# A change to a kernel

A Trainium2 kernel in raw Bass. Each change is traced through the code before it is run; then its result is given, and at the end why.

## The inputs

From the reference program:

~~~python
kernel_name = 'mk_gps_d1_gnn_r8_08c565'
~~~

The reference program's inputs, by name, type and shape:

~~~text
x: float32 [6250, 256]
src: int32 [100000]
dst: int32 [100000]
edge_attr_64: float32 [100000, 64]
node_vec1: float32 [6250, 1]
L0_gnn_W_self: float32 [256, 256]
L0_gnn_W_func: float32 [256, 256]
L0_gnn_W_att: float32 [1, 576]
L0_mix_Wq: float32 [256, 256]
L0_mix_bq: float32 [256]
L0_mix_Wk: float32 [256, 256]
L0_mix_bk: float32 [256]
L0_mix_Wv: float32 [256, 256]
L0_mix_bv: float32 [256]
L0_mix_Wo: float32 [256, 256]
L0_mix_bo: float32 [256]
L0_mix_W1: float32 [256, 1024]
L0_mix_b1: float32 [1024]
L0_mix_W2: float32 [1024, 256]
L0_mix_b2: float32 [256]
L0_mix_ln1_g: float32 [256]
L0_mix_ln1_b: float32 [256]
L0_mix_ln2_g: float32 [256]
L0_mix_ln2_b: float32 [256]
L0_ffn_router_w1: float32 [256, 128]
L0_ffn_router_b1: float32 [128]
L0_ffn_router_w2: float32 [128, 6]
L0_ffn_router_b2: float32 [6]
L0_ffn_expert_w1: float32 [6, 256, 256]
L0_ffn_expert_b1: float32 [6, 256]
L0_ffn_expert_w2: float32 [6, 256, 256]
L0_ffn_expert_b2: float32 [6, 256]
L0_ffn_expert_w3: float32 [6, 256, 256]
L0_ffn_expert_b3: float32 [6, 256]
~~~

## The kernel

This version passes the check below. Parts that the changes do not touch are left out, as marked.

~~~python
from contextlib import ExitStack
import concourse.bass as bass
from concourse import mybir
F32 = mybir.dt.float32
I32 = mybir.dt.int32
U32 = mybir.dt.uint32
BF16 = mybir.dt.bfloat16
F32R = mybir.dt.float32r
ALU = mybir.AluOpType
ACT = mybir.ActivationFunctionType
AX = mybir.AxisListType
N, D = 6250, 256
E, ED = 100000, 64
R = 125
GROUP = 2 * R
GROUPS = N // GROUP
BLOCKS = N // R
LISTS = E // R
KEYS = 8
STEPS = 850
QS, CS = 85, 10
JH = CS // 2
LROW = CS * R
RUN = 17
# ... lines 25 to 36 stand in the diff
FF = 1024
FC = FF // 128
HEAD = 32
EXPERTS = 6
# ... lines 41 to 47 stand in the diff
LN = 6
CBUF = 4
WIN = BLOCKS + RUN - 1
WINDOW = [(max(0, RUN * k - BLOCKS + 1), min(RUN * k + RUN, LISTS)) for k in range(RUNS)]
CHUNK = 32
PIECES = 4
EDGES = CHUNK // PIECES
ALL_PIECES = LISTS // CHUNK * PIECES
FIRST = 4
PIECE_AT = [None] * FIRST + [2 * p - 43 for p in range(FIRST, 8)] + [8 * p - 86 for p in range(8, ALL_PIECES)]
GIN = [(GROUPS + LN - 1 - k) // LN for k in range(LN)]
KB, PB, KK = 5, 3, (0, 1)
HELD = 4
KEY_GROUPS = list(range(GROUPS - HELD, GROUPS)) + list(range(GROUPS - HELD))
KV = [-36, -36, -35, -34, -33, -32, -31, -28, -25, -22, -19, -16, -12] + [-8 + 7 * i for i in range(GROUPS - 13)]
EVEN = [int(q >= 13) for q in range(GROUPS)]
KIN = [len([q for q in range(HELD, GROUPS) if q % KB == k]) for k in range(KB)]
KV_END = KV[-1] + 7
MIX0, PERIOD = 84, 28
HIDDEN_AT = (25, 26, 27, PERIOD + 2, PERIOD + 3, PERIOD + 4, PERIOD + 6, PERIOD + 7)
DOWN_AT = tuple(PERIOD + z for z in (8, 9, 10, 13, 14, 15, 16, 17))
ROTATION = (0, 1, 3, 4, 5, 6)
INDEX_AT, BLOCKS_AT = 17, 6
PRODUCTS = [(kind, g, j) for i in range(1, GROUPS + 1) for kind, g, j in
            [("func", i - 1, 0), ("func", i - 1, 1)]
            + ([("index", i - INDEX_AT, 0)] if INDEX_AT <= i < INDEX_AT + 4 else [])
            + ([("blocks", 0, 0), ("blocks", 0, 1)] if i == BLOCKS_AT else [])] + [("spread", k, h) for k in range(PART) for h in range(2)]
SLOT = {p: n for n, p in enumerate(PRODUCTS)}
READ_BY = {"func": "scored", "index": "a_done", "blocks": "spread"}
XB = 4
FB = 3
TAB_DVE = dict(lists=1, att=2, tabs=3, blocks=4, bias=5, packed=6)
TAB_PE = dict(counts=1, att=2, blocks=3)
FOUT = [(GROUPS + FB - 1 - k) // FB for k in range(FB)]
TOUT = [(GROUPS + XB - 1 - k) // XB for k in range(XB)]
BIG = 1e30
EPS = 1e-5
ROUND = 12582912.0
T = 128
JT = T // 128
BACK = 6
PACK = 9
EPACK = 7
PARTS = (9, 10, 6)
ROUTE0 = (None, 0, 11)
RANKS_IN = (6, 1, 1)
TURN_IN = (1, 5)
TILES = tuple((2 * GROUP * n + EXPERTS * (T - 1)) // T for n in PARTS)
GROUP0 = tuple(sum(PARTS[:k]) for k in range(len(PARTS)))
TILE0 = tuple(sum(TILES[:k]) for k in range(len(PARTS)))
ALL_TILES = sum(TILES)
SPARE_ROWS = T * (ALL_TILES - TILE0[1])
PART_OF = [k for k, n in enumerate(PARTS) for _ in range(n)]
TPART = [k for k, n in enumerate(TILES) for _ in range(n)]
FILLS = tuple(-(-T * n // (128 * (GROUPS - 1))) for n in TILES)
class Own:
    def __init__(self, eng, sem, per, group):
        self.eng, self.sem, self.per, self.group, self.k = eng, sem, per, group, 0
    def did(self, ins):
        ins.then_inc(self.sem, 1)
        self.k += 1
    def settle(self):
        self.eng.wait_ge(self.sem, self.group * self.per + self.k)
    def end(self):
        assert self.k == self.per, (self.k, self.per)
def freed(eng, sem, count):
    if not (isinstance(count, int) and count <= 0):
        eng.wait_ge(sem, count)
def repeated(eng, n, body, first=0, peeled=1):
    for i in range(first, first + peeled):
        body(i)
    with eng.Fori(first + peeled, n) as i:
        body(i)
def build(nc, x, src, dst, attr, wselfT, wfuncT, wfunc, att_nodes, att_edge, wq, wk, wv, wo, w1, w2,
          bq, b1, bkv, rowvecs, rw1, rb1, rw2, rb2, ew1, ew2, ew3, eb1, eb2, eb3, b2col, out):
    assert STEPS >= LISTS + BLOCKS - 1 and QS * CS == STEPS
    ctx = ExitStack()
    with ctx:
        def sb(name, shape, dt=F32, stack=ctx):
            return stack.enter_context(nc.sbuf_tensor(name, shape, dt))
        sems = {}
        def s(name):
            if name not in sems:
                sems[name] = ctx.enter_context(nc.semaphore(name))
            return sems[name]
# ... lines 133 to 159 left out
        iota_w = sb("iota_w", [RUNS, 1])
# ... lines 161 to 198 left out
        gates = acc[0:RUNS, after_s2 + 140:after_s2 + 140 + (TABLES + 2 + 4) * RUN].rearrange("p (k n) -> p k n", n=RUN)
        dlast = sb("dlast", [LISTS // KEYS, KEYS], I32)
        mark = sb("mark", [RUNS, 1])
        before = sb("before", [TABLES, 1])
# ... lines 203 to 243 left out
        m_z, m_ys, m_yT = w(6, [R, 2, D]), [w(7, [R, 2, D]), m_y2], w(9, [128, 2, GROUP])
# ... lines 245 to 273 left out
        r_cum = wexp[0:R, LATE + 200:LATE + 200 + NB * EXPERTS]
        r_e = wexp[0:R, LATE + 400:LATE + 400 + 4 * EXPERTS].rearrange("p (k n) -> p k n", k=4)
        te_f = wexp[0:1, LATE + 430:LATE + 430 + EPACK * EPACK]
        six = wexp[0:R, LATE + 490:LATE + 490 + EXPERTS]
        tri, ones = wexp[0:R, LATE + 500:LATE + 500 + R], wexp[0:R, LATE + 630:LATE + 630 + R]
        assert 8 * NB <= 200 and NB * EXPERTS <= 200 and LATE + 630 + R <= RING * ROW
        f_s = [wexp[0:R, 2 * ROW * k:2 * ROW * (k + 1)].rearrange("p (j n) -> p j n", j=2) for k in range(FB)]
        wfunc_s = wexp[:, 1600:1600 + 2 * D].rearrange("p (c n) -> p c n", c=2)
        wfuncT_s = wexp[:, 2112:2112 + 2 * ROW].rearrange("p (c n) -> p c n", c=2)
        blk_row = wexp[0:1, 2640:2640 + STEPS].bitcast(I32)
        blk_f = wexp[0:1, 3500:3500 + STEPS]
        blk_s = wexp[0:1, 4360:4360 + GROUPS * PACK]
        assert FB * 2 * ROW <= 1600 and 4360 + GROUPS * PACK <= RING * ROW
        rowt = sb("rowt", [RUN, 2, R + 1])
        ew_w = sb("ew_w", [WIN, 2, R])
        row_of, sel = sb("row_of", [WIN, 2, RUN]), sb("sel", [WIN, 2, RUN])
        ctab = sb("ctab", [1, 2, 2, RUN])
        frel = sb("frel", [R, 2, RUN])
        k_u = sb("k_u", [R, RUN])
        k_e, k_f, k_b = sb("k_e", [RUN, R]), sb("k_f", [RUN, R]), sb("k_b", [RUN, R])
        k_m, k_rows, k_mi = sb("k_m", [1, 2, 1 + RUN]), sb("k_rows", [1, 3, RUN]), sb("k_mi", [RUN, 1])
        k_cm, corr, a_p = sb("k_cm", [R, RUN]), sb("corr", [R, 2, RUN]), sb("a_p", [R, 2, RUN])
        place = ExitStack()
        wq_s = sb("wq_s", [128, 2, D], stack=place)
        wo_s = sb("wo_s", [128, 2, D], stack=place)
        w1_s = sb("w1_s", [128, 2, FF], stack=place)
        w2_s = sb("w2_s", [128, FC, D], stack=place)
        kvbd = sb("kvbd", [128, 2, 128], stack=place)
        ksbd = sb("ksbd", [128, 2, 128], stack=place)
        a_src = sb("a_src", [R, QS, CS], I32, stack=place)
        a_rel = sb("a_rel", [R, QS, CS], stack=place)
        s2_p = sb("s2_p", [R, CS * QS, PART], BF16, stack=place)
        rel_oh = sb("rel_oh", [128, RUN * R + 3], BF16, stack=place)
        onehot = sb("onehot", [R, AHEAD, R], stack=place)
        place.close()
        place = ExitStack()
        g_all = sb("g_all", [128, 19, 2, D], stack=place)
        g_x, g_xT, g_h1 = ([g_all[:, a + k] for k in range(n)] for a, n in ((0, 3), (3, 2), (5, 2)))
        g_h2, g_y = [g_all[:, 7 + k] for k in range(2)], [g_all[:, 9 + k // 2, k % 2] for k in range(4)]
        c_xn, c_x2 = ([w(2 * a, [R, 2, D]), w(2 * a + 1, [R, 2, D])] + [g_all[0:R, 3 + 2 * a + k] for k in range(2)]
                      for a in (1, 2))
        c_xnT = [w(k, [128, 2, GROUP]) for k in range(2)] + [g_all[:, 3 + k].rearrange("p j n -> p (j n)")[:, 0:2 * GROUP]
                                                             .rearrange("p (c n) -> p c n", c=2) for k in range(2)]
        o_in = [g_all[0:R, 11 + k] for k in range(4)]
        b3_bc = g_all[:, 16:19].rearrange("p a j n -> p (a j) n")
        g_tail = wexp[:, LATE + 768:LATE + 768 + 4 * 2 * D].rearrange("p (a j n) -> p a j n", a=4, j=2)
        g_w1, g_w2 = ([g_tail[:, a + k] for k in range(2)] for a in (0, 2))
        place.close()
        sb("loop_end", [128, 2 * D + 2 * D + 2 * FF + FC * D + 2 * 128 * 2])
        bank = [ctx.enter_context(nc.psum_tensor(f"bank{i}", [128, 512], F32)) for i in range(8)]
        def pt(b):
            return bank[b][:, 0:2 * GROUP].rearrange("p (c n) -> p c n", c=2)
        def pr_(b):
            return bank[b][0:R, :].rearrange("p (j n) -> p j n", j=2)
        def ph(b):
            return bank[b][:, :].rearrange("p (c n) -> p c n", c=2)
        def apart(eng, name):
            eng.sem_inc(s(name), 1)
        def blocks_of_part(p):
            return range(2 * GROUP0[p], 2 * (GROUP0[p] + PARTS[p]))
        def after_tile(k):
            p = TPART[k]
            if p == 0:
                return []
            b = blocks_of_part(p - 1)
            if p == 1:
                return [b[j] for j in range(len(b)) if k == TILE0[1] + BACK + 3 + 2 * j]
            z, m = k - TILE0[p] - BACK, TILES[p] - BACK
            return [] if z < 0 else [b[a] for a in range(z * len(b) // m, (z + 1) * len(b) // m)]
        def last_blocks():
            return blocks_of_part(len(PARTS) - 1)
        def group_loads(k):
            return 32 * GIN[k] + 80 * len(range(k, GROUPS, CBUF))
        def block_loads(b):
            return 32 * len(range(2 * PARTS[0] + (b - 2 * PARTS[0]) % 4, b + 1, 4))
        def scattered(t):
            return 16 * len(range(TILE0[1] + (t - TILE0[1]) % 4, t + 1, 4))
        assert TILES[1] > BACK + 1 + 4 * PARTS[0] and TILES[2] - BACK >= 2 * PARTS[1]
        block = ctx.enter_context(nc.Block())
        LOADS_MIX, LOADS_LATE, CONSTS = 20, 3 * EXPERTS, 18
# ... lines 354 to 360 stand in the diff
            return [(q, j) for q in range(GROUPS) for j in range(2) if KV[q] + EVEN[q] * j == n]
        def kv_read_at(n):
            return [(q, j) for q in range(GROUPS) for j in range(2) if KV[q] + EVEN[q] * (j + 1) == n]
        def kv_sum_at(n):
            return [(q, j) for q in range(GROUPS) for j in range(2) if (KV[q] + 4 + j if EVEN[q] else KV[q + 1]) == n]
        def piece_at(n):
            return [p for p in range(FIRST, ALL_PIECES) if PIECE_AT[p] == n]
        stepping = (3, 4, 7)
        chain = bank[2]
        k_look, k_far, k_moved = chain[:, 0:PART * RUN], chain[0:R, 64:64 + RUN], chain[0:R, 96:96 + RUN]
        k_turn, k_ends, k_col = chain[0:RUN, 128:128 + R], chain[0:1, 256:256 + 2 * RUN], chain[0:RUN, 300:301]
        @block.sync
        def _(sp):
            def load(sem, dst_, src_):
                sp.dma_start(dst_, src_).then_inc(s(sem), 16)
            def load_rows(sem, dst_, src_):
                for a, b in ((0, SPLIT), (SPLIT, R)):
                    sp.dma_start(dst_[a:b], src_[a:b]).then_inc(s(sem), 16)
            with nc.allow_non_contiguous_dma(reason="one index of each pair of edge tiles"):
                load("dlast_in", dlast[:], dst.rearrange("(p k e) -> p k e", k=KEYS, e=R)[:, :, R - 1:R]
                     .rearrange("p k e -> p (k e)"))
            cols = lambda t: t.rearrange("(c p) n -> p c n", p=128)
            def x_in(g):
                freed(sp, s("turned"), g - LN + 1)
                load_rows(f"group_in{g % LN}", n_x[g % LN], rows_of(x, g))
            def columns_out(g):
                sp.wait_ge(s("columns"), g + 1)
                load(f"tiles_out{g % XB}", xnT_d[g], n_xT[g % XB].rearrange("p c n -> p (c n)"))
            attr_v = attr.rearrange("(c p q k) f -> c q p k f", p=R, q=PIECES, k=EDGES)
            def attr_in(p):
                freed(sp, s("attr_used"), p - 1)
                load_rows(f"attr_in{p % 2}", attr_s[:, p % 2], attr_v[p // PIECES][p % PIECES])
            def ew_out(c):
                sp.wait_ge(s("attr_used"), PIECES * (c + 1))
                freed(sp, s("ew_out"), 16 * c)
                load("ew_out", ew_d[CHUNK * c:CHUNK * (c + 1)].rearrange("t e -> (t e)").rearrange("(p k) -> p k", p=R), ew_c[:, c % 2])
            def mix_weights(k):
                if k >= LOADS_MIX - 4:
                    a = k - LOADS_MIX + 4
                    load("w2_in", rv[:, a, :], rowvecs[(1, 2, 4, 5)[a]:(1, 2, 4, 5)[a] + 1, :].to_broadcast([R, D]))
                else:
                    to, src_ = ((wo_s[:], cols(wo)), (bv_r[:], bkv[:, D:2 * D]), (wq_s[:], cols(wq)), (w1_s[:], cols(w1)), (w2_s[:], cols(w2)),
                                (bq_c[:], bq), (b1_c[:], b1),
                                (rb2_bc[:], rb2.to_broadcast([R, EXPERTS])), (rb1_c[:], rb1), (eb_c[:, 0], eb1), (eb_c[:, 1], eb2),
                                (wself_s[:], cols(wselfT)), (rw1_s[:], cols(rw1)), (rw2_s[:], rw2), (b2_c[:], b2col),
                                (m_x[:, 0], rowvecs[3:4, :].to_broadcast([R, D])))[k]
                    load("w2_in", to, src_)
            def by_run(t):
                return t.rearrange("k (s z) -> s k z", z=RUN)
            x_in(0)
            load("wf_in", wfunc_s, cols(wfunc))
            load("wf_in", attn_c[:], att_nodes)
            load("wf_in", wfuncT_s[:, :, 0:D], cols(wfuncT))
            for g in range(1, LN):
                x_in(g)
            for k, row_ in enumerate((bkv[:, 0:D], rowvecs[0:1, :])):
                load("bias_in", b_r[:, 0, k * D:(k + 1) * D], row_.to_broadcast([PART, D]))
            load("bias_in", awe[:], att_edge.to_broadcast([R, ED]))
            mix_weights(3)
            mix_weights(4)
            for g in range(GROUPS):
                columns_out(g)
                if g + LN < GROUPS:
                    x_in(g + LN)
                if g == 5:
                    sp.wait_ge(s("tab_dve"), TAB_DVE["tabs"])
                    load("blk_out", blk_d.rearrange("(q c) -> q c", c=CS), tab_i[:, 1, :])
                if g == 6:
                    sp.wait_ge(s("blk_out"), 16)
                    load("blk_in", blk_row, blk_d[None, :])
                    sp.wait_ge(s("consts"), CONSTS)
                    with nc.allow_non_contiguous_dma(reason="one cell ahead of each table"):
                        load("pre_out", pre_d[:, 0:1], before[:])
                if g == 10:
                    load("wkv_in", wk_s, cols(wk))
                if g == 12:
                    load("wkv_in", wv_s, cols(wv))
                if g == 18:
                    sp.wait_ge(s("lr_done"), 1)
                    load("tables_out", rel_d.rearrange("(q c) e -> q (c e)", c=CS), lr_l)
                    sp.wait_ge(s("lists_done"), 1)
                    load("tables_out", reset_d.rearrange("(q c) e -> q (c e)", c=CS), reset)
                    sp.wait_ge(s("lists_done"), 1 + TABLES)
                    load("pre_out", pre_d[:, 1:].rearrange("k (q c) -> q k c", c=CS), pre)
                if g == 20:
                    sp.wait_ge(s("pre_out"), 32)
                    load("pre_in", gates[:, 0:TABLES, :], by_run(pre_d[:, 1:]))
                    load("pre_in", gates[:, TABLES:TABLES + 2, :], by_run(pre_d[1:3, 0:STEPS]))
                if g in (13, 14, 19, 21):
                    attr_in((13, 14, 19, 21).index(g))
            def relative_in(k):
                freed(sp, s("k_pe"), scored(k - 1, "s2"))
                load("rel_in", rel_oh[:, 0:RUN * R], rel_d[RUN * k:RUN * (k + 1)].rearrange("t e -> (t e)")[None, :].to_broadcast([128, RUN * R]))
            def run_in(k):
                h = k % 2
                a, b = WINDOW[k]
                freed(sp, s("k_dve"), scored(k - 2, "p"))
                load(f"run_in{h}", rowt[:, h, 0:R], reset_d[RUN * k:RUN * (k + 1)])
                load(f"run_in{h}", ctab[:, h], gate_d[0:2, RUN * k:RUN * (k + 1)].rearrange("(o k) z -> o k z", o=1))
                load(f"run_in{h}", frel[:, h], gate_d[2:3, RUN * k:RUN * (k + 1)].to_broadcast([R, RUN]))
                load(f"run_in{h}", row_of[:, h], gate_d[3:4, RUN * k:RUN * (k + 1)].to_broadcast([WIN, RUN]))
                sp.wait_ge(s("ew_out"), 16 * ((min(RUN * k + RUN, LISTS) - 1) // CHUNK + 1))
                load(f"run_in{h}", ew_w[0:b - a, h], ew_d[a:b])
            def kv_in(q):
                g = KEY_GROUPS[q]
                sp.wait_ge(s(f"tiles_out{g % XB}"), 16 * (g // XB + 1))
                if q == HELD:
                    sp.wait_ge(s("turned"), GROUPS - HELD)
                elif q < HELD + KB:
                    was = KEY_GROUPS[q - KB]
                    sp.wait_ge(s(f"tiles_out{was % XB}"), 16 * TOUT[was % XB])
                freed(sp, s("kv_ps"), 2 * (q - KB + 1))
                load(f"kv_in{q % KB}", k_xT[q % KB].rearrange("p c n -> p (c n)"), xnT_d[g])
                freed(sp, s("kv_sum"), q - KB + 1)
                load_rows(f"kv_in{q % KB}", k_x[q % KB], rows_of(x, g))
            kv_in(HELD)
            sp.wait_ge(s("gates"), 4)
            load("tables_out", by_run(gate_d), gates[:, TABLES + 2:, :])
            ew_out(0)
            attr_in(4)
            sp.wait_ge(s("v_ones"), FB + 3)
            sp.wait_ge(s("tables_out"), 48)
            relative_in(0)
            attr_in(5)
            run_in(0)
            def mix_in(g):
                if g == 0:
                    sp.wait_ge(s("kv_ps"), 2 * (GROUPS - 2))
                freed(sp, s("m_q"), g)
                load("m_xnT", xnT_in.rearrange("p c n -> p (c n)"), xnT_d[g])
            def x_again(g):
# ... lines 492 to 497 stand in the diff
                load_rows("xn_out", rows_of(xn_rows, g), m_xs[g % 2])
            def mix_out(g):
                sp.wait_ge(s("m_out"), g + 1)
                load_rows("m_stored", rows_of(mix_rows, g), m_o)
            fill_v = [t.rearrange("(g a p) d -> g p a d", a=FILLS[p], p=128) for p, t in enumerate(sorted_d)]
            def fills(i):
                for p, n in enumerate(FILLS):
                    load("filled", fill_v[p][bass.ds(i, 1)].rearrange("g p a d -> (g p) a d"),
                         zrow[:, None, :].to_broadcast([128, n, D + 1]))
            for n in range(-LEAD, STEPS):
                for q in range(HELD + 1, GROUPS):
                    if n == KV[q - KB + 1]:
                        kv_in(q)
                for p in range(FIRST + 2, ALL_PIECES):
                    if n == (PIECE_AT[p] - 14 if p >= 10 else PIECE_AT[p - 2] + 1):
                        attr_in(p)
                for c in range(1, LISTS // CHUNK):
# ... lines 515 to 523 stand in the diff
                        mix_weights(k)
                for g, at in mix_at(n):
                    if at == -10:
                        mix_in(g)
                    if at == 2:
                        x_again(g)
                    if at == 43:
                        xn_out(g)
                    if at == 40 and g < GROUPS - 1:
                        fills(g)
                    if at == PERIOD + 35:
                        mix_out(g)
            def group_in(g):
                freed(sp, s("c_t"), g - CBUF + 1)
                freed(sp, s("c_x1"), g - CBUF + 1)
                load(f"group_in{g % CBUF}", c_xnT[g % CBUF].rearrange("p c n -> p (c n)"), xnT_d[g])
                for to, rows in ((c_xn, xn_rows), (c_x2, mix_rows)):
                    load_rows(f"group_in{g % CBUF}", to[g % CBUF], rows_of(rows, g))
            sp.wait_ge(s("m_q"), GROUPS)
            sp.wait_ge(s("m_o_ps"), GROUPS)
            sp.wait_ge(s("xn_out"), 32 * GROUPS)
            sp.wait_ge(s("m_stored"), 32 * GROUPS)
            group_in(0)
            group_in(1)
            sp.wait_ge(s("stepped"), STEPS)
            sp.wait_ge(s("summed"), STEPS)
            group_in(2)
            group_in(3)
            load("b3_in", b3_bc.rearrange("p e n -> p (e n)"), eb3.rearrange("e n -> (e n)")[None, :].to_broadcast([128, EXPERTS * D]))
            for g in range(4, GROUPS):
                group_in(g)
                for n in range(2 * (g - 4), min(2 * (g - 3), LOADS_LATE)):
                    load("wexp_in", wexpv[:, n // EXPERTS, n % EXPERTS], cols((ew1, ew2, ew3)[n // EXPERTS][n % EXPERTS]))
            def tile_in(k):
                p = TPART[k]
                if k == TILE0[p]:
                    sp.wait_ge(s(f"sent{p}"), 16 * 4 * PARTS[p])
                freed(sp, s("g_T"), k - 2)
                freed(sp, s("g_id"), k - 2 - TILE0[1])
                z = k - TILE0[p]
                load(f"kv_in{k % 3}", g_x[k % 3].rearrange("p j n -> p (j n)")[:, 0:D + 1], sorted_d[p][T * z:T * (z + 1)])
            y_of = y_d[SPARE_ROWS:].rearrange("(k t) d -> t k d", k=2)
            def tile_out(k):
                sp.wait_ge(s("g_y"), k + 1)
                load(f"tiles_out{k % 4}", y_first[T * k:T * (k + 1)], g_y[k % 4])
            def block_in(b):
                if b % 2 == 0 and b // 2 in GROUP0:
                    done = TILE0[PART_OF[b // 2]] + TILES[PART_OF[b // 2]]
                    for t in range(done - 4, done):
                        sp.wait_ge(s(f"scattered{t % 4}"), scattered(t))
                freed(sp, s("o_sum"), b - 3)
                load_rows(f"group_in{b % 4}", o_in[b % 4], y_of[R * b:R * (b + 1)])
            def block_out(b):
                sp.wait_ge(s("o_sum"), b + 1)
                load_rows(f"f_out{b % 2}", out[R * b:R * (b + 1)], accv[:, b, 0:D])
            sp.wait_ge(s("filled"), 16 * len(PARTS) * (GROUPS - 1))
            sp.wait_ge(s("c_t"), GROUPS)
            for k in range(5):
                tile_in(k)
            for k in range(ALL_TILES):
                if k + 5 < ALL_TILES:
                    tile_in(k + 5)
                if k < TILE0[1]:
                    tile_out(k)
                if k >= TILE0[2]:
                    for b in after_tile(k + 2) if k + 2 < ALL_TILES else []:
                        block_in(b)
                for b in after_tile(k):
                    block_out(b)
            for b in last_blocks():
                block_in(b)
            for k in range(2):
                sp.wait_ge(s(f"f_out{k}"), 32 * (FOUT[k] + BLOCKS // 2))
        @block.gpsimd
        def _(pool):
            own = Own(pool, s("pool_own"), 0, 0)
            iota = dict(allow_small_or_imprecise_dtypes=True)
            pool.iota(iota_k[:], [[1, KEYS]], base=0, channel_multiplier=KEYS, **iota).then_inc(s("consts"), 1)
            pool.iota(iota_q, [[1, QS]], base=0, channel_multiplier=0, **iota).then_inc(s("consts"), 1)
            pool.iota(iota_s[:], [[1, CS]], base=0, channel_multiplier=CS, **iota).then_inc(s("consts"), 1)
# ... lines 604 to 692 left out
        def _(pe):
# ... lines 694 to 716 left out
            def transposes(g):
                pe.wait_ge(s("normed"), g + 1)
                freed(pe, s("columns"), g)
                for c in range(2):
                    for j in range(2):
                        last = pe.transpose(pt(2)[:, c, j * R:(j + 1) * R], n_x[g % LN][:, j, c * 128:(c + 1) * 128],
# ... lines 723 to 815 left out
            def queries(g, o):
# ... lines 817 to 819 left out
                for c in range(2):
                    last = mm(pt(0)[:, o, :], wq_s[:, c, o * 128:(o + 1) * 128], xnT_in[:, c, :], c == 0, c == 1)
                if o == 1:
                    last.then_inc(s("m_q"), 1)
            def attention(g):
                pe.wait_ge(s("m_phi"), g + 1)
                freed(pe, s("m_yT"), g)
                for o in range(2):
                    last = mm(pt(1)[:, o, :], ksbd[:, o, :], m_n[:, o, :], True, True)
# ... lines 829 to 836 left out
            def turn(g):
                pe.wait_ge(s("m_y"), 2 * (g + 1))
                for c in range(2):
                    for j in range(2):
                        last = pe.transpose(pt(1)[:, c, j * R:(j + 1) * R], m_ys[g % 2][:, j, c * 128:(c + 1) * 128],
# ... lines 842 to 857 left out
            def look_up(k):
                pe.wait_ge(s("k_dve"), scored(k, "oh3"))
# ... lines 860 to 863 left out
            def turn_scores(k):
                pe.wait_ge(s("k_dve"), scored(k, "u1"))
                h, rows_ = k % 2, WINDOW[k][1] - WINDOW[k][0]
                mm(k_turn, k_u[:], ident[0:R, 0:R], True, False)
                mm(k_turn, sel[0:rows_, h, :], ew_w[0:rows_, h, :], False, True).then_inc(s("k_pe"), 1)
# ... lines 869 to 872 left out
            def carried(k):
                pe.wait_ge(s("k_dve"), scored(k, "row"))
# ... lines 875 to 879 left out
            def scores(n):
                for k, at in reversed(runs_at(n)):
                    for what, do in (("s2", look_up), ("ut", turn_scores), ("fl", ends), ("col", carried), ("pt", turn_back)):
                        if at == BY_PE[what]:
# ... lines 884 to 889 left out
            for n in range(-LEAD, STEPS):
# ... lines 891 to 929 left out
            def norm_turn(g):
                pe.wait_ge(s("c_normed"), 2 * (g + 1))
                freed(pe, s("c_xT"), g - 1)
                for c in range(2):
                    for j in range(2):
                        last = pe.transpose(pt(TURN_IN[g % 2])[:, c, j * R:(j + 1) * R],
# ... lines 936 to 1032 left out
        def _(act):
# ... lines 1034 to 1046 left out
            def n_columns(g):
# ... lines 1048 to 1050 left out
                act.activation(n_xT[g % XB], pt(2), ACT.Copy).then_inc(s("columns"), 1)
# ... lines 1052 to 1097 left out
            def m_whole(g):
                act.wait_ge(s("m_z"), 2 * (g + 1))
# ... lines 1100 to 1112 left out
            def m_queries(g, o):
# ... lines 1114 to 1117 left out
                act.activation(m_e[:, o], pt(0)[:, o], ACT.Exp, bias=bq_c[:, o:o + 1]).then_inc(s("m_qread"), 1)
                act.activation(m_r[:, o], pt(0)[:, o], ACT.Relu, bias=bq_c[:, o:o + 1]).then_inc(s("m_qread"), 1)
            def m_logarithm(g):
                act.wait_ge(s("m_nd"), g + 1)
                freed(act, s("m_att"), g)
                act.activation(m_q, pt(1), ACT.Ln, bias=eps_d[:]).then_inc(s("m_inv"), 1)
# ... lines 1124 to 1128 left out
            def m_turn(g):
                act.wait_ge(s("m_T"), g + 1)
                freed(act, s("m_h"), g * 8)
                act.activation(m_yT, pt(1), ACT.Copy).then_inc(s("m_yT"), 1)
# ... lines 1133 to 1151 left out
            def rescale(k):
                act.wait_ge(s("k_dve"), scored(k, "cm"))
                freed(act, s("summed"), RUN * (k - 1))
                act.activation(corr[:, k % 2, :], k_cm[:], ACT.Exp, scale=-1.0).then_inc(s("k_corr"), 1)
            def select(n):
                for k, at in runs_at(n):
                    if at == CORR:
                        rescale(k)
                if n == -STOCK:
                    distances(0)
                if 0 <= n + STOCK and n + STOCK + 1 < STEPS:
                    distances(n + STOCK + 1)
                if 0 <= n + STOCK < STEPS:
                    shares(n + STOCK)
            act.wait_ge(s("affine"), 2)
            for n in range(-LEAD, STEPS):
# ... lines 1168 to 1206 left out
            def norm_copy(g):
                act.wait_ge(s("c_T1"), g + 1)
                freed(act, s("c_rh_ps"), g - 1)
                act.activation(c_xT[g % 2], pt(TURN_IN[g % 2]), ACT.Copy).then_inc(s("c_xT"), 1)
# ... lines 1211 to 1293 left out
        def _(v):
# ... lines 1295 to 1553 left out
            def m_residual(g):
                v.wait_ge(s("m_x_in"), 32 * (g + 1))
                v.wait_ge(s("m_o_ps"), g + 1)
                for j in range(2):
                    b = 2 * g + j
                    v.scalar_tensor_tensor(m_z[:, j], m_xs[g % 2][:, j], rstd_all[:, b:b + 1], pr_(1)[:, j], ALU.mult,
                                           ALU.add).then_inc(s("m_z"), 1)
            def m_spread(g, own, j):
                v.wait_ge(s("m_z"), 2 * (g + 1))
                spread_of(own, m_z, st, j)
            def m_centred(own, z, mv_, k, j):
                own.did(v.scalar_tensor_tensor(z[:, j], z[:, j], mv_[:, j, 0:1], rv[:, k, :], ALU.subtract, ALU.mult))
            def m_normed(g, own, j):
# ... lines 1567 to 1574 left out
                v.scalar_tensor_tensor(m_ys[g % 2][:, j], m_z[:, j], rstd[:, j:j + 1], rv[:, 1, :], ALU.mult, ALU.add).then_inc(s("m_y"), 1)
# ... lines 1576 to 1598 left out
            def of_target(k):
                v.wait_ge(s("k_pe"), scored(k, "s2"))
                v.tensor_reduce(k_u[:], k_look[0:R].rearrange("p (z k) -> p z k", k=PART), AX.X, ALU.add).then_inc(s("k_dve"), 1)
            def of_source(k):
                v.wait_ge(s("k_dve"), scored(k, "u0"))
                v.wait_ge(s(f"rows_in{k % 3}"), 16 * RUN * (k // 3 + 1))
                v.tensor_tensor(k_u[:], k_u[:], ring[:, RUN * (k % 3):RUN * (k % 3 + 1), D + 1], ALU.add).then_inc(s("k_dve"), 1)
            def rows_of_edges(k):
                v.wait_ge(s(f"run_in{k % 2}"), 80 * (k // 2 + 1))
                v.tensor_scalar(sel[:, k % 2, :], row_of[:, k % 2, :], iota_p[0:WIN], None, ALU.is_equal).then_inc(s("k_dve"), 1)
            def leaky(k):
                v.wait_ge(s("k_pe"), scored(k, "ut"))
# ... lines 1611 to 1613 left out
            def forward(k):
                v.wait_ge(s("k_dve"), scored(k, "le"))
                v.tensor_tensor_scan(k_f[:], rowt[:, k % 2, 0:R], k_e[:], -BIG, ALU.add, ALU.max).then_inc(s("k_dve"), 1)
            def backward(k):
                v.wait_ge(s("k_dve"), scored(k, "sf"))
                v.tensor_tensor_scan(k_b[:, ::-1], rowt[:, k % 2, R:0:-1], k_f[:, ::-1], -BIG, ALU.add, ALU.max).then_inc(s("k_dve"), 1)
            def running(k):
                v.wait_ge(s("k_pe"), scored(k, "fl"))
# ... lines 1622 to 1628 left out
            def carries(k):
                v.wait_ge(s("k_dve"), scored(k, "run"))
# ... lines 1631 to 1635 left out
            def moved(k):
                v.wait_ge(s("k_pe"), scored(k, "col"))
# ... lines 1638 to 1640 left out
            def whole_max(k):
                v.wait_ge(s("k_dve"), scored(k, "mi"))
                v.tensor_tensor_scan(k_f[:], rowt[:, k % 2, 0:R], k_b[:], k_mi[:], ALU.add, ALU.max).then_inc(s("k_dve"), 1)
            def below_max(k):
                v.wait_ge(s("k_dve"), scored(k, "f2"))
                v.tensor_tensor(k_e[:], k_e[:], k_f[:], ALU.subtract).then_inc(s("k_dve"), 1)
            def kept(k):
                v.wait_ge(s("k_pe"), scored(k, "pt"))
                freed(v, s("onehot"), RUN * (k - 1))
                v.tensor_scalar(a_p[:, k % 2, :], k_far, LEAST, None, ALU.max).then_inc(s("k_dve"), 1)
            def scores(n):
                for k, at in runs_at(n):
                    for piece in range(4):
                        if at == BY_DVE[f"oh{piece}"]:
                            one_hot(k, piece)
                    if at == BY_DVE["u0"]:
                        of_target(k)
                        of_source(k)
                    if at == BY_DVE["sel"]:
                        rows_of_edges(k)
                    if at == BY_DVE["le"]:
                        leaky(k)
                    if at == BY_DVE["sf"]:
                        forward(k)
                    if at == BY_DVE["sb"]:
                        backward(k)
                    if at == BY_DVE["run"]:
                        running(k)
                    if at == BY_DVE["row"]:
                        carries(k)
                    if at == BY_DVE["mi"]:
                        moved(k)
                    if at == BY_DVE["f2"]:
                        whole_max(k)
                    if at == BY_DVE["p"]:
                        below_max(k)
                    if at == BY_DVE["ap"]:
# ... lines 1678 to 1688 left out
            def mix(g, at):
# ... lines 1690 to 1702 left out
                if at in (18, 19):
                    v.wait_ge(s("var"), 2 * (GROUPS + g + 1))
                    m_centred(mid[g], m_z, mv, 0, at - 18)
# ... lines 1706 to 1723 left out
            for n in range(-LEAD, STEPS):
# ... lines 1725 to 1739 left out
                if n == -LEAD:
# ... lines 1741 to 1817 left out
            def row(p, k):
# ... lines 1819 to 1821 left out
            def route_scores(p):
                v.wait_ge(s("c_lg"), GROUP0[p] + PARTS[p])
                o.did(v.tensor_reduce(row(p, 0), blocks_in(p, lg_b), AX.X, ALU.max))
                o.settle()
                v.tensor_tensor(wide(p, r_pr), blocks_in(p, lg_b), along(p, 0), ALU.subtract).then_inc(s("r_dve"), 1)
            def route_shares(p):
                pr = wide(p, r_pr)
                v.wait_ge(s("r_act"), 2 * p + 1)
                o.did(v.tensor_reduce(row(p, 1), pr, AX.X, ALU.add))
                o.settle()
                o.did(v.reciprocal(row(p, 1), row(p, 1)))
# ... lines 1833 to 1835 left out
            def route_best(p, k):
                oh, pr = wide(p, r_oh[k]), wide(p, r_pr)
                o.did(v.tensor_reduce(row(p, k), pr, AX.X, ALU.max))
# ... lines 1839 to 1843 left out
                o.did(v.tensor_reduce(row(p, 2), oh, AX.X, ALU.min))
# ... lines 1845 to 1850 left out
                else:
                    v.tensor_tensor(row(p, 3), row(p, 1), row(p, 0), ALU.subtract).then_inc(s("r_dve"), 1)
# ... lines 1853 to 1862 left out
            def route_weights(p):
                w_ = blocks_in(p, rt_w)
                v.wait_ge(s("r_act"), 2 * p + 2)
                o.did(v.tensor_scalar(row(p, 5), row(p, 4), 1.0, None, ALU.add))
                o.settle()
                o.did(v.reciprocal(w_[:, :, 0], row(p, 5)))
                o.settle()
                o.did(v.tensor_tensor(w_[:, :, 1], w_[:, :, 0], row(p, 4), ALU.mult))
# ... lines 1871 to 1891 left out
            def route_slots(p):
# ... lines 1893 to 1896 left out
                for k in range(2):
                    o.did(v.tensor_reduce(row(p, 6 + k), wide(p, r_oh[k]), AX.X, ALU.add))
# ... lines 1899 to 1902 left out
                for k in range(2):
                    o.did(v.tensor_copy(blocks_in(p, rt_i)[:, :, k], row(p, 6 + k)))
# ... lines 1905 to 2019 left out
def lay_out(i):
# ... lines 2021 to 2023 left out
    col = lambda b: c(b.reshape(-1, 128).T)
    return dict(
# ... lines 2026 to 2030 left out
        bq=col(a["L0_mix_bq"]), b1=col(a["L0_mix_b1"]),
        bkv=c(np.concatenate([a["L0_mix_bk"], a["L0_mix_bv"]])[None]),
        rowvecs=c(np.stack([a["L0_mix_" + k] for k in ("bo", "ln1_g", "ln1_b", "b2", "ln2_g", "ln2_b")])),
        rw1=a["L0_ffn_router_w1"], rb1=col(a["L0_ffn_router_b1"]), rw2=a["L0_ffn_router_w2"], rb2=a["L0_ffn_router_b2"][None],
# ... lines 2035 to 2037 left out
        b2col=col(a["L0_mix_b2"]),
    )
def kernel(**inputs):
    import concourse.bacc as bacc
    from concourse.bass_utils import run_bass_kernel_spmd as run
# ... lines 2043 to 2048 left out
    r = run(nc, [{f"in_{n}": arrays[n] for n in _INS}], core_ids=[0])
    return r.results[0]["out_0"]
~~~

## The check

Each version is built for the chip and then run in the instruction-level simulator with its race detector on. The run must end, and the outputs must be finite and agree with the reference within bounds. A version can fail by a data race, a semaphore race, a deadlock, NaN or inf, wrong values, a read of memory that it has not written, or a refusal by the build. The simulator fills memory that was never written with NaN and refuses most reads of bytes that still belong to an earlier tile.

## Change 1, to the kernel above

~~~diff
--- before.py
+++ after.py
@@ -25,12 +25,12 @@
 RUNS = STEPS // RUN
 RING = 3 * RUN
 ROW = D + 2
-LEAD = 36
+LEAD, SOFT = 36, 28
 RIN = [(RUNS + 2 - k) // 3 for k in range(3)] + [0]
 TABLES = 4
-BY_DVE = dict(oh0=0, oh1=1, oh2=2, oh3=3, sel=6, u0=8, u1=8, t=11, le=11, sf=12, sb=13, start=16, run=16, min=17, max=17, row=17, mi=20, cm=20, f2=21, p=22, ap=25)
-BY_PE = dict(s2=5, ut=10, fl=15, col=19, pt=24)
-CORR = 23
+BY_DVE = dict(oh0=0, oh1=1, oh2=2, oh3=3, sel=6, u0=8, u1=8, t=10, le=10, sf=11, sb=12, start=14, run=14, min=14, max=14, row=14, mi=16, cm=16, f2=17, p=18, ap=20)
+BY_PE = dict(s2=5, ut=9, fl=13, col=15, pt=19)
+CORR = 18
 ORDER = {by: {w: n + 1 for n, w in enumerate(sorted(((k, what) for k in range(RUNS) for what in at),
                                                     key=lambda w: (RUN * w[0] + at[w[1]], first * w[0], list(at).index(w[1]))))}
          for by, at, first in (("dve", BY_DVE, 1), ("pe", BY_PE, -1))}
@@ -41,7 +41,7 @@
 PART = 3
 ZS = STEPS // GROUPS
 AHEAD = 10
-STOCK = 8
+STOCK = 6
 APART = 1e3
 LEAST = -3e4
 SPLIT = 112
@@ -354,7 +354,7 @@
         def scored(k, what):
             return ORDER["dve" if what in BY_DVE else "pe"][k, what] if k >= 0 else 0
         def runs_at(n):
-            return [(k, n + LEAD - RUN * k) for k in range(max(0, (n + LEAD) // RUN - 1), min(RUNS, (n + LEAD) // RUN + 1))]
+            return [(k, n + SOFT - RUN * k) for k in range(max(0, (n + SOFT) // RUN - 1), min(RUNS, (n + SOFT) // RUN + 1)) if n + SOFT >= RUN * k]
         def mix_at(n):
             return [(g, n - MIX0 - PERIOD * g) for g in range(GROUPS)]
         def kv_at(n):
@@ -492,6 +492,7 @@
                 if g == 0:
                     sp.wait_ge(s("kv_done"), 1)
                 freed(sp, s("xn_out"), 32 * (g - 1))
+                freed(sp, s("m_z"), 2 * g)
                 load_rows("m_x_in", m_xs[g % 2], rows_of(x, g))
             def xn_out(g):
                 sp.wait_ge(s("xn_made"), 2 * (GROUPS - HELD + g + 1))
@@ -515,9 +516,9 @@
                     if n == PIECE_AT[PIECES * c + PIECES - 1] + 1:
                         ew_out(c)
                 for k in range(1, RUNS):
-                    if n == RUN * k - 47:
+                    if n == RUN * k - 39:
                         relative_in(k)
-                    if n == RUN * k - 41:
+                    if n == RUN * k - 33:
                         run_in(k)
                 for k in range(LOADS_MIX):
                     if n == 4 + 2 * k and k not in (3, 4):
~~~

### Trace

1. Hunks in order.
 - Constants: new `SOFT = 28`. `BY_DVE`, `BY_PE` and `CORR` are compressed (ap 25→20, pt 24→19, CORR 23→18). They feed `ORDER`, hence the `k_dve`/`k_pe` values, and touch bank 2 (`chain`), `k_u`, `k_e`, `k_cm`, `corr`, `a_p`.
 - `STOCK` 8→6: the ACT look-ahead in `select`.
 - `runs_at`: offset `LEAD`→`SOFT`, plus a guard.
 - `x_again`: a new SP wait on `m_z`, on the load of `m_xs`.
 - `relative_in` moves from 17k-47 to 17k-39, and `run_in` from 17k-41 to 17k-33. They write `rel_oh`, `rowt`, `ctab`, `frel`, `row_of`, `ew_w`.

2. `runs_at` by hand. At n=-36, n+SOFT=-8 and -8//17=-1, so the range is (0,0), which is empty. At n=-28 it gives (0,0). At n=-11, n+SOFT=17 gives (0,17),(1,0). At n=825, n+SOFT=853 and 853//17=50, so k runs 49..49 with at=20, the last `ap`. Offsets run 0..33 and every stage lies in 0..20, so each stage is met exactly once per run. The guard never removes a pair.

3. Does `ORDER` still match emission? For DVE the key is (17k+at, k, list index), and the loop goes over ascending k, emitting in the order oh, u0, sel, le, sf, sb, run, row, mi, f2, p, ap. Stages sharing a step are u0/u1 at 8, t/le at 10, start/run/min/max/row at 14 and mi/cm at 16. `running` is emitted before `carries`, as the list has it. Runs k and k+1 meet at times 17, 18 and 20 (f2 with oh0, p with oh1, ap with oh3), and the smaller k goes first in both. On PE the offsets 5, 9, 13, 15, 19 plus 17 give 22 at the earliest, so no step holds two stages. The counts agree.

4. Does the chain close on itself within a run? PE ut 9 waits u1 at 8; `leaky` at 10 waits ut at 9; `forward` at 11 and `backward` at 12 wait on DVE; fl 13 precedes `running` 14, whose wait is `scored(k, "fl")`; `carries` follows in the same step and waits `scored(k, "run")`, an earlier instruction on that queue. `carried` at 15 waits "row" at 14; `moved` at 16 waits "col" at 15; f2 17, p 18, `kept` at 20 waits "pt" at 19. Every printed cross-engine wait points to a strictly earlier step, so no cycle appears here. The waits inside `ends` and `turn_back` are left out.

5. Bank 2: can PE write while DVE reads? The Trainium skill's PSUM page says any two engines on one bank and quadrant at once collide, so disjoint columns do not help. Within a run, ut waits u1 (after u0 read `k_look`), and col waits row. Between runs, PE's `look_up(k+1)` writes at time 22 and waits `scored(k+1, "oh3")`. oh3 of k+1 is at 20, and `kept(k)`, which reads `k_far`, is also at 20 with the smaller k, so it is earlier on DVE. The Vector queue is strict FIFO per the same skill, and oh3 counts after ap in `k_dve`. The wait therefore covers the last read. Runs no longer interleave on this bank at all.

6. Single buffers across runs. `k_e`: `leaky(k+1)` at 27 follows `kept(k)`, which waited for the PE turn of k. `k_u`: u0 of k+1 at 25 follows ut of k through le. `k_cm`: cm of k+1 at 33 against ACT's read at 18; the DVE lines that would wait on `k_corr` are left out, and the spacing moves from 14 to 15 steps, so this diff does not tighten it.

7. `STOCK=6`. ACT at n=-6 issues `distances(0)`, `distances(1)`, `shares(0)`; at n=842 `distances(849)`; at n=843 shares alone. Indices 0..849 are all covered. Look-ahead is 7 steps against `AHEAD = 10` slots, less than before. Is `a_p` ready? `kept(k)` is at n=17k-8 on DVE, `distances(17k)` at n=17k-7 on ACT, and `rescale(k)` at 17k-10. Could that make a cycle? `shares(17k)`, issued by ACT at 17k-6, needs DVE at 17k-8, which needs PE at 17k-9, which needs shares of about step 17k-9, issued by ACT at 17k-15. There are nine steps of slack. The reverse guards `freed(v, s("onehot"), RUN * (k - 1))` and `freed(act, s("summed"), RUN * (k - 1))` concern steps up to 17k-18, issued by ACT at n=17k-24 and summed near 17k-18. Both come earlier.

8. `relative_in(k)` at 17k-39 waits s2 of k-1, which PE issues at 17(k-1)+5-28 = 17k-40; oh0 of k starts at 17k-28. For k=1 the load is at -22, inside the loop. `run_in(k)` at 17k-33 waits "p" of k-2 at 17k-44; the first use, sel, is at 17k-22. Could `run_in` wait for an `ew_out` that SP issues later? It needs chunk c=(17k+16)//32 (capped). `ew_out(c)` is issued at 32c-61, at most 17k-45, hence before 17k-33. For k=1, c=1: issued at PIECE_AT[7]+1=-28, before -16. Order holds.

9. Does the release at "p" cover every reader of half h? `rowt` is last read by `whole_max` (f2, before p), `ew_w` by ut, `row_of` by sel; all are earlier in the chain. The reader lines of `ctab` and `frel` are partly omitted, but their stages precede p in the list.

10. The new wait. `x_again(g)` is issued at n=84+28g+2 and waits `m_z` ≥ 2g, that is residuals 0..g-1, two increments each. g=0 is skipped by `freed`. For g=1, n=114 and `m_residual(0)` sits before the `m_centred` at offsets 18, 19 (n=102, 103). For g=24 the load is at 758, and residual 23 comes before n=746. The load that residual needs, `x_again(g-1)`, is 28 steps earlier on SP, so no hang.

11. What does it order? `m_residual(g-1)` waits `m_x_in` ≥ 32g. Load g cannot now add to `m_x_in` until that wait has passed, so increments of two loads cannot mix. It also puts residual g-2's read of `m_xs[g%2]` before the overwrite. The older wait `xn_out` 32(g-1) sees `xn_out(g-2)` issued at 84+28g-13, before this load, and `xn_out(g-1)` at +15, after it, so its value is exact. A different engine waiting on `m_x_in` for group g-1 would already find 32g reached.

12. Weighing: step numbers keep producers ahead of consumers by at least one step, semaphore counts are recomputed from `ORDER`, and no shape or space changes. The riskiest access is the bank 2 write of `look_up(k+1)` against `kept(k)`, closed by the wait on `scored(k+1, "oh3")`. What remains is an order in omitted lines that had rested on the old timing, as `m_x_in` appears to have done. The forecast is a pass.

Verdict before the run: it passes the check (chance of passing: 75 in 100).

### Result

The version passed the check. It also gave the right result on a Trainium2 chip.

## Why change 1 passed

A near version failed with a semaphore race:

~~~text
SemaphoreRace: SP (I-1466) increments semaphore 148:m_x_in from 768 to 784 and is not ordered after DVE (I-42821)'s wait for it >= 768, which can be met by SP (I-1437) (incremented it to 768) and also by this update: on hardware the wait may pass after either.
~~~

From that version to this one:

~~~diff
--- before.py
+++ after.py
@@ -493,4 +493,5 @@
                     sp.wait_ge(s("kv_done"), 1)
                 freed(sp, s("xn_out"), 32 * (g - 1))
+                freed(sp, s("m_z"), 2 * g)
                 load_rows("m_x_in", m_xs[g % 2], rows_of(x, g))
             def xn_out(g):
~~~

The weak place is `m_x_in`. Load g adds to the semaphore that `m_residual(g-1)` waits on with `32 * (g + 1)`, which is 32g there. The message shows the rule: an increment that can also meet a wait is a semaphore race when it is ordered neither after that wait nor after the increments that the wait counted.

In the near version, DVE's wait for 768 = 32 × 24 is residual 23, and SP's 768→784 is the first half of `x_again(24)`. The added `freed(sp, s("m_z"), 2 * g)` requires 48 at g=24. Residual 23 supplies the last two increments, after its wait passed.

The old timing gave this order by accident. `x_again(24)` is issued at n=758. `run_in(47)` came earlier in that same step (17·47−41=758) and waited for DVE's "p" of run 45, at n=751. Residual 23 is no later than n=746, offset 18. Now `run_in(47)` is at 766 and `relative_in(47)` at 760. SP's latest score waits before the load reach only "p" of run 44 (n=738) and, through PE, oh3 of run 45 (n=740). Residual 23's exact step is left out; the message implies that these waits miss it.

The trace in hindsight. Steps 10 and 11 decided it: the new wait cannot hang, and it holds load g back until residual g-1's wait has passed. Step 1 slips in counting `CORR` among what feeds `ORDER`: `ORDER` is built from `BY_DVE` and `BY_PE` alone, and `CORR` only places `rescale` in `select`. One sentence of step 11 names a second safeguard: "A different engine waiting on `m_x_in` for group g-1 would already find 32g reached"; through the new wait the next increment is ordered after the increments that such a wait counts, which is enough even if that engine's wait passes later. The `k_corr` guard in step 6 and the `shares` dependency in step 7 rested on left-out lines; the pass settles them for this run. Step 12's suspicion that `m_x_in` had rested on old timing is confirmed, though it ranked bank 2 as riskier.

To carry over. When a change shifts a pipeline's steps, check each cumulative semaphore whose next increment follows a wait only through another stage's waits: recount which of those waits still precedes the increment, at the last trips too.
